# Two-layer graph network with block attention, feed-forward, memory retrieval and normalisation

A Trainium2 kernel in Tile, and a series of changes to it. Each change is traced through the code, then its result is given.

The kernel first sorts the edges by node window: a counting loop, the code after it and a scatter loop fill `order` and `window` in DRAM, with 128 edge slots per tile and K tiles per block. Layer 0 then walks NB blocks of 512 nodes, and `weave` interleaves row gathers and one-hot matmuls, which add into `agg`, with eight-head attention whose result goes to `attn_d`. Three more loops apply the local network, the feed-forward network and the first normalisation; the first two keep their values in `agg`, and the third writes `xs_d[0]` and `nx_d[0]`. Layer 1 repeats aggregation, key-value retrieval and an update loop three times, with the last update writing `out`. Semaphores derived from the recorded reads and writes order the engines and DMAs, and each pool tag has a fixed number of slots that are reused once all accesses to the earlier tile are done.

## The inputs

The reference program's inputs, by name, type and shape:

~~~text
x: float32 [32768, 128]
src: int32 [524288]
dst: int32 [524288]
L0_gnn_eps: float32 []
L0_gnn_W_loc1: float32 [128, 256]
L0_gnn_b_loc1: float32 [256]
L0_gnn_W_loc2: float32 [256, 128]
L0_gnn_b_loc2: float32 [128]
L0_gnn_g1: float32 [128]
L0_gnn_beta1: float32 [128]
L0_gnn_Wq: float32 [128, 128]
L0_gnn_bq: float32 [128]
L0_gnn_Wk: float32 [128, 128]
L0_gnn_bk: float32 [128]
L0_gnn_Wv: float32 [128, 128]
L0_gnn_bv: float32 [128]
L0_gnn_Wo: float32 [128, 128]
L0_gnn_bo: float32 [128]
L0_gnn_g2: float32 [128]
L0_gnn_beta2: float32 [128]
L0_gnn_Wf1: float32 [128, 256]
L0_gnn_bf1: float32 [256]
L0_gnn_Wf2: float32 [256, 128]
L0_gnn_bf2: float32 [128]
L0_gnn_g3: float32 [128]
L0_gnn_beta3: float32 [128]
L1_gnn_Wq: float32 [128, 128]
L1_gnn_bq: float32 [128]
L1_gnn_keys: float32 [512, 128]
L1_gnn_values: float32 [512, 128]
L1_gnn_ln_w: float32 [128]
L1_gnn_ln_b: float32 [128]
~~~

## The kernel

This version passes the check below.

~~~python
from contextlib import ExitStack
import concourse.bass as bass
import concourse.tile as tile
from concourse import mybir
from concourse.bass import ds
from concourse.masks import make_identity
from concourse._compat import with_exitstack
F32 = mybir.dt.float32
I32 = mybir.dt.int32
AF = mybir.ActivationFunctionType
OP = mybir.AluOpType
AX = mybir.AxisListType
DVE = mybir.EngineType.DVE
PSUM = bass.MemoryType.PSUM
P = 128
D = 128
BLK = 512
NCH = BLK // P
H = 8
DH = 16
EJ = 64
T_STEPS = 3
EPS = 1e-5
AHEAD = 2
UNROLL = 4
VECS = (
    "L0_gnn_b_loc2", "L0_gnn_g1", "L0_gnn_beta1", "L0_gnn_bq", "L0_gnn_bk", "L0_gnn_bv",
    "L0_gnn_bo", "L0_gnn_g2", "L0_gnn_beta2", "L0_gnn_bf2", "L0_gnn_g3", "L0_gnn_beta3",
    "L1_gnn_bq",
)
HALVES = ("L0_gnn_b_loc1", "L0_gnn_bf1")
@with_exitstack
def tile_gnn_resnorm(ctx: ExitStack, tc: tile.TileContext, a: dict, out: bass.AP):
    nc = tc.nc
    N = a["x"].shape[0]
    E = a["src"].shape[0]
    NB = N // BLK
    NW = N // P
    NT = E // P + NW
    K = NT // NB
    NE = E // (P * EJ)
    KEYS = a["keysT"].shape[1]
    assert NT % NB == 0 and N % BLK == 0 and E % (P * EJ) == 0 and KEYS == BLK
    def dram(name, shape, dt=F32):
        return nc.dram_tensor(name, shape, dt, kind="Internal").ap()
    order = {k: dram(f"order_{k}", (P * NT, 2), I32) for k in ("dst", "src")}
    window = {k: dram(f"window_{k}", (NB, K), I32) for k in ("dst", "src")}
    attn_d = dram("attn_d", (NB, P, BLK))
    part_d = dram("part_d", (N, D))
    xs_d = [dram(f"x_d{t}", (N, D)) for t in range(T_STEPS)]
    nx_d = [dram(f"nx_d{t}", (N, D)) for t in range(T_STEPS)]
    def block(t, i):
        return t.rearrange("(b c p) d -> b p c d", c=NCH, p=P)[ds(i, 1)].rearrange("o p c d -> (o p) c d")
    def one(ap):
        return ap.rearrange("p o d -> p (o d)")
    cp = ctx.enter_context(tc.tile_pool(name="consts", bufs=1))
    ident = cp.tile([P, P], F32, name="ident")
    make_identity(nc, ident)
    iota = cp.tile([P, P], F32, name="iota")
    nc.gpsimd.iota(iota, pattern=[[1, P]], base=0, channel_multiplier=0,
                   allow_small_or_imprecise_dtypes=True)
    lane = cp.tile([P, 1], I32, name="lane")
    nc.gpsimd.iota(lane, pattern=[[0, 1]], base=0, channel_multiplier=1)
    odd_i = cp.tile([P, 1], I32, name="odd_i")
    nc.vector.tensor_scalar(odd_i, lane, 4, 1, op0=OP.logical_shift_right, op1=OP.bitwise_and)
    odd = cp.tile([P, 1], F32, name="odd")
    nc.vector.tensor_copy(odd, odd_i)
    even = cp.tile([P, 1], F32, name="even")
    nc.vector.tensor_scalar(even, odd, -1.0, 1.0, op0=OP.mult, op1=OP.add)
    eps_c = cp.tile([P, 1], F32, name="eps_c")
    nc.vector.memset(eps_c, EPS)
    eps1 = cp.tile([P, 1], F32, name="eps1")
    nc.sync.dma_start(eps1, a["eps"])
    nc.vector.tensor_scalar(eps1, eps1, 1.0, None, op0=OP.add)
    vec = cp.tile([P, len(VECS)], F32, name="vec")
    nc.sync.dma_start(vec, a["vecs"])
    half = cp.tile([P, 2 * len(HALVES)], F32, name="half")
    nc.sync.dma_start(half, a["halves"])
    v = {n: vec[:, k:k + 1] for k, n in enumerate(VECS)}
    b1 = [half[:, k:k + 1] for k in range(2)]
    bf1 = [half[:, 2 + k:3 + k] for k in range(2)]
    ln_w = cp.tile([P, D], F32, name="ln_w")
    ln_b = cp.tile([P, D], F32, name="ln_b")
    for t, n in ((ln_w, "ln_w"), (ln_b, "ln_b")):
        nc.sync.dma_start(t, bass.AP(tensor=a[n].tensor, offset=a[n].offset, ap=[[0, P], [1, D]]))
    w = {}
    for n in ("Wq", "Wk", "Wv", "Wo", "WqT"):
        w[n] = cp.tile([P, D], F32, name=f"w_{n}")
        nc.scalar.dma_start(w[n], a[n])
    for n in ("W_loc1", "Wf1"):
        w[n] = cp.tile([P, 2 * D], F32, name=f"w_{n}")
        nc.scalar.dma_start(w[n], a[n])
    for n in ("W_loc2", "Wf2"):
        w[n] = cp.tile([P, 2, D], F32, name=f"w_{n}")
        nc.scalar.dma_start(w[n], a[n].rearrange("(c p) d -> p c d", p=P))
    keysT = cp.tile([P, KEYS], F32, name="keysT")
    nc.scalar.dma_start(keysT, a["keysT"])
    values = cp.tile([P, NCH, D], F32, name="values")
    nc.scalar.dma_start(values, a["values"].rearrange("(c p) d -> p c d", p=P))
    dinv = cp.tile([P, NW], F32, name="dinv")
    dinv01 = cp.tile([P, NW], F32, name="dinv01")
    stats_u = cp.tile([P, NB, 6], F32, name="stats_u")
    stats_w = cp.tile([P, NB, 6], F32, name="stats_w")
    stats_v = cp.tile([P, NB, 6], F32, name="stats_v")
    def edges(name, i):
        return a[name].rearrange("(i p j) -> i p j", p=P, j=EJ)[ds(i, 1)].rearrange("o p j -> (o p) j")
    with tc.tile_pool(name="so1", bufs=1) as sp, tc.tile_pool(name="so2", bufs=2) as wp, \
            tc.tile_pool(name="so_ps", bufs=2, space=PSUM) as pp:
        fill = sp.tile([P, K, 2], I32, name="fill")
        nc.vector.memset(fill[:, :, 0:1], 0)
        nc.vector.memset(fill[:, :, 1:2], P)
        for k in ("dst", "src"):
            nc.sync.dma_start(
                order[k].rearrange("(p b k) c -> p b (k c)", p=P, b=NB),
                fill.rearrange("p k c -> p (k c)")[:, None, :].to_broadcast([P, NB, 2 * K]))
        iotaw = sp.tile([P, NW], F32, name="iotaw")
        nc.gpsimd.iota(iotaw, pattern=[[1, NW]], base=0, channel_multiplier=0,
                       allow_small_or_imprecise_dtypes=True)
        before = sp.tile([P, P], F32, name="before")
        lane_f = sp.tile([P, 1], F32, name="lane_f")
        nc.vector.tensor_copy(lane_f, lane)
        nc.vector.tensor_scalar(before, iota, lane_f, None, op0=OP.is_gt)
        ones = sp.tile([P, max(P, NW)], F32, name="ones")
        nc.vector.memset(ones, 1.0)
        count, base = {}, {}
        for k in ("dst", "src"):
            count[k] = sp.tile([P, NW], F32, name=f"count_{k}")
            nc.vector.memset(count[k], 0.0)
        def load_edges(i):
            raw, win = {}, {}
            for k, q in (("dst", nc.sync), ("src", nc.scalar)):
                raw[k] = wp.tile([P, EJ], I32, name=f"raw_{k}")
                q.dma_start(raw[k], edges(k, i))
            for k in ("dst", "src"):
                wi = wp.tile([P, EJ], I32, name=f"wi_{k}")
                nc.vector.tensor_scalar(wi, raw[k], 7, None, op0=OP.logical_shift_right)
                win[k] = wp.tile([P, EJ], F32, name=f"win_{k}")
                nc.vector.tensor_copy(win[k], wi)
            return raw, win
        with tc.For_i(0, NE, 1) as i:
            raw, win = load_edges(i)
            for j in range(EJ):
                for k in ("dst", "src"):
                    nc.vector.scalar_tensor_tensor(count[k], iotaw, win[k][:, j:j + 1], count[k],
                                                   op0=OP.is_equal, op1=OP.add)
        NP = min(P, NW)
        C = NT // NP
        tval = sp.tile([NP, C], F32, name="tval")
        nc.gpsimd.iota(tval, pattern=[[1, C]], base=0, channel_multiplier=C,
                       allow_small_or_imprecise_dtypes=True)
        for k in ("dst", "src"):
            pre = pp.tile([P, NW], F32, name="pre")
            nc.tensor.matmul(pre, before, count[k], start=True, stop=True)
            tot = pp.tile([P, NW], F32, name="tot")
            nc.tensor.matmul(tot, ones[:, :P], count[k], start=True, stop=True)
            nt_i = wp.tile([P, NW], I32, name="nt_i")
            nc.vector.tensor_scalar(nt_i, tot, float(P - 1), None, op0=OP.add)
            nc.vector.tensor_scalar(nt_i, nt_i, 7, None, op0=OP.logical_shift_right)
            nt = wp.tile([P, NW], F32, name="nt")
            nc.vector.tensor_copy(nt, nt_i)
            tend = wp.tile([P, NW], F32, name="tend")
            nc.vector.tensor_tensor_scan(tend, ones[:, :NW], nt, 0.0, op0=OP.mult, op1=OP.add)
            first = wp.tile([P, NW], F32, name="first")
            nc.vector.tensor_sub(first, tend, nt)
            base[k] = sp.tile([P, NW], F32, name=f"base_{k}")
            nc.vector.scalar_tensor_tensor(base[k], first, float(P), pre, op0=OP.mult, op1=OP.add)
            wid = wp.tile([NP, C], F32, name="wid")
            for c in range(C):
                scr = wp.tile([P, NW], F32, name="scr")
                nc.vector.tensor_scalar(scr[:NP], tend[:NP], tval[:, c:c + 1], None, op0=OP.is_le,
                                        op1=OP.add, accum_out=wid[:, c:c + 1])
            wid_i = wp.tile([NP, C], I32, name="wid_i")
            nc.vector.tensor_scalar(wid_i, wid, float(NW - 1), None, op0=OP.min)
            nc.sync.dma_start(window[k].rearrange("b k -> (b k)").rearrange("(p c) -> p c", p=NP), wid_i)
        with tc.For_i(0, NE, 1) as i:
            raw, win = load_edges(i)
            pay, pos = {}, {}
            for k, o in (("dst", "src"), ("src", "dst")):
                pay[k] = wp.tile([P, EJ, 2], I32, name=f"pay_{k}")
                nc.vector.tensor_copy(pay[k][:, :, 0], raw[o])
                nc.vector.tensor_scalar(pay[k][:, :, 1], raw[k], P - 1, None, op0=OP.bitwise_and)
                pos[k] = wp.tile([P, EJ], F32, name=f"pos_{k}")
            HJ = EJ // 4
            for h in range(4):
                for j in range(h * HJ, (h + 1) * HJ):
                    for k in ("dst", "src"):
                        scr = wp.tile([P, NW], F32, name="scr")
                        nc.vector.scalar_tensor_tensor(scr, iotaw, win[k][:, j:j + 1], base[k],
                                                       op0=OP.is_equal, op1=OP.mult,
                                                       accum_out=pos[k][:, j:j + 1])
                        nc.vector.scalar_tensor_tensor(base[k], iotaw, win[k][:, j:j + 1], base[k],
                                                       op0=OP.is_equal, op1=OP.add)
                for k in ("dst", "src"):
                    sl = slice(h * HJ, (h + 1) * HJ)
                    pi = wp.tile([P, HJ], I32, name=f"pi_{k}")
                    nc.vector.tensor_copy(pi, pos[k][:, sl])
                    ti = wp.tile([P, HJ], I32, name=f"ti_{k}")
                    nc.vector.tensor_scalar(ti, pi, 7, None, op0=OP.logical_shift_right)
                    nc.vector.tensor_scalar(pi, pi, P - 1, None, op0=OP.bitwise_and)
                    slot = wp.tile([P, HJ], I32, name=f"slot_{k}")
                    nc.vector.scalar_tensor_tensor(slot, pi, float(NT), ti, op0=OP.mult, op1=OP.add)
                    for j in range(HJ):
                        s = nc.gpsimd.indirect_dma_start(
                            out=order[k], out_offset=bass.IndirectOffsetOnAxis(ap=slot[:, j:j + 1], axis=0),
                            in_=pay[k][:, h * HJ + j, :], in_offset=None)
                        tc.declare_no_dep(s.ins, group=f"scatter_{k}", reason="every edge has its own slot")
                        tc.add_to_no_dep_group(f"scatter_{k}", s.ins)
    def blocks(n):
        n = min(n, NB)
        with tc.For_i(0, NB // n, 1) as turn:
            for u in range(n):
                yield turn * n + u
    def segment_tiles(i, key, table, agg, wp, g_tiles, pp, width):
        ch = wp.tile([P, K, 2], I32, name="ch")
        nc.sync.dma_start(ch, order[key].rearrange("(p t) c -> p t c", p=P)[:, ds(i * K, K), :])
        wt = wp.tile([1, K], I32, name="wt")
        nc.sync.dma_start(wt, window[key][ds(i, 1)])
        loc = wp.tile([P, K], F32, name="loc")
        nc.vector.tensor_copy(loc, ch[:, :, 1])
        state = {}
        def step(k):
            g = k % 4
            if g == 0:
                n = min(4, K - k)
                oh = wp.tile([P, 4, P], F32, name="oh", bufs=3)
                nc.vector.tensor_tensor(oh[:, :n], iota[:, None, :].to_broadcast([P, n, P]),
                                        loc[:, k:k + n].unsqueeze(2).to_broadcast([P, n, P]), OP.is_equal)
                _, ws = nc.values_load_multi_w_load_instructions(
                    wt[0:1, k:k + n], engines=[DVE], min_val=0, max_val=NW - 1,
                    skip_runtime_bounds_check_because="clamped to the last window where it is computed")
                state.update(oh=oh, ws=ws)
            rows = g_tiles[k % len(g_tiles)]
            nc.gpsimd.indirect_dma_start(out=rows[:, :D], out_offset=None, in_=table,
                                         in_offset=bass.IndirectOffsetOnAxis(ap=ch[:, k, 0:1], axis=0))
            ps = pp.tile([P, width], F32, name="seg")
            nc.tensor.matmul(ps, state["oh"][:, g, :], rows[:, :width], start=True, stop=True)
            dst = one(agg[:, ds(state["ws"][g], 1), :])
            nc.vector.tensor_tensor(dst, dst, ps, OP.add)
        return [lambda k=k: step(k) for k in range(K)]
    def weave(steps, rounds):
        done = 0
        for r, f in enumerate(rounds):
            f()
            upto = (r + 1) * len(steps) // len(rounds)
            for s in steps[done:upto]:
                s()
            done = upto
    def transpose_block(pp, src, name):
        ps = pp.tile([P, NCH, P], F32, name="tr")
        for c in range(NCH):
            nc.tensor.transpose(ps[:, c, :], src[:, c, :], ident)
        return ps.rearrange("p c n -> p (c n)")
    def softmax_rows(wp, s, sums):
        nm = wp.tile([P, 1], F32, name="nm", bufs=4)
        nc.vector.tensor_reduce(nm, s, AX.X, OP.max, negate=True)
        pr = wp.tile([P, BLK], F32, name="pr", bufs=AHEAD + 2)
        nc.scalar.activation(pr, s, AF.Exp, bias=nm, accum_out=sums)
        return pr
    def transposed(pp, pr, pt):
        ps = pp.tile([P, NCH, P], F32, name="tr")
        for c in range(NCH):
            nc.tensor.transpose(ps[:, c, :], pr[:, c * P:(c + 1) * P], ident)
        nc.scalar.copy(pt, ps)
    def layer_norm(wp, y, o, scale=None, shift=None):
        st = wp.tile([P, NCH, 6], F32, name="ln_st")
        mv = wp.tile([P, NCH, 2], F32, name="ln_mv")
        for c in range(NCH):
            nc.vector.bn_stats(st[:, c, :], y[:, c, :])
            nc.vector.bn_aggr(mv[:, c, :], st[:, c, :])
        rs = wp.tile([P, NCH], F32, name="ln_rs")
        nc.scalar.activation(rs, mv[:, :, 1], AF.Sqrt, bias=eps_c)
        nc.vector.reciprocal(rs, rs)
        for c in range(NCH):
            nc.vector.tensor_scalar(o[:, c, :], y[:, c, :], mv[:, c, 0:1], rs[:, c:c + 1],
                                    op0=OP.subtract, op1=OP.mult)
        if scale is not None:
            nc.vector.tensor_mul(o, o, scale[:, None, :].to_broadcast([P, NCH, D]))
            nc.vector.tensor_add(o, o, shift[:, None, :].to_broadcast([P, NCH, D]))
    def bn_coefs(stats, g, b, name):
        mv = cp.tile([P, 2], F32, name=f"mv_{name}")
        nc.vector.bn_aggr(mv, stats.rearrange("p b s -> p (b s)"))
        s = cp.tile([P, 1], F32, name=f"s_{name}")
        nc.scalar.activation(s, mv[:, 1:2], AF.Sqrt, bias=eps_c)
        nc.vector.reciprocal(s, s)
        nc.vector.tensor_mul(s, s, g)
        c = cp.tile([P, 1], F32, name=f"c_{name}")
        nc.vector.tensor_mul(c, mv[:, 0:1], s)
        nc.vector.tensor_sub(c, b, c)
        return s, c
    def mlp(wp, pp, hT, w1, bias1, w2, extra=None):
        act = wp.tile([P, 2, BLK], F32, name="act")
        for c in range(2):
            ps = pp.tile([P, BLK], F32, name="mm")
            nc.tensor.matmul(ps, w1[:, c * D:(c + 1) * D], hT, start=True, stop=True)
            nc.scalar.activation(act[:, c, :], ps, AF.Relu, bias=bias1[c])
        ps = pp.tile([P, BLK], F32, name="mm")
        for c in range(2):
            nc.tensor.matmul(ps, w2[:, c, :], act[:, c, :], start=(c == 0), stop=(c == 1))
        return ps
    def gather_tiles(pool, width):
        tiles = [pool.tile([P, width], F32, name=f"rows{k}") for k in range(8)]
        if width > D:
            for t in tiles:
                nc.vector.memset(t[:, D:], 1.0)
        return tiles
    with tc.tile_pool(name="l0", bufs=1) as bp:
        agg = bp.tile([P, NW, D + 1], F32, name="agg0")
        nc.vector.memset(agg, 0.0)
        def acols(i):
            return agg[:, ds(i * NCH, NCH), 0:D]
        with tc.tile_pool(name="l0g", bufs=1) as gp, tc.tile_pool(name="l0w", bufs=2) as wp, \
                tc.tile_pool(name="l0_tr", bufs=2, space=PSUM) as p_tr, \
                tc.tile_pool(name="l0_s", bufs=3, space=PSUM) as p_s, \
                tc.tile_pool(name="l0_o", bufs=1, space=PSUM) as p_o, \
                tc.tile_pool(name="l0_seg", bufs=2, space=PSUM) as p_g:
            g_tiles = gather_tiles(gp, D + 1)
            vz = gp.tile([P, NCH, H // 2, 4, DH], F32, name="vz")
            nc.vector.memset(vz, 0.0)
            for i in blocks(2):
                xb = wp.tile([P, NCH, D], F32, name="xb")
                nc.sync.dma_start(xb, block(a["x"], i))
                steps = segment_tiles(i, "dst", a["x"], agg, wp, g_tiles, p_g, D + 1)
                t = {}
                def project():
                    ps = transpose_block(p_tr, xb, "x")
                    t["xT"] = xT = wp.tile([P, BLK], F32, name="xT", bufs=1)
                    nc.scalar.copy(xT, ps)
                    ps = p_s.tile([P, BLK], F32, name="s")
                    nc.tensor.matmul(ps, w["Wq"], xT, start=True, stop=True)
                    t["q"] = wp.tile([P, BLK], F32, name="qT", bufs=1)
                    nc.vector.tensor_scalar(t["q"], ps, v["L0_gnn_bq"], DH ** -0.5, op0=OP.add, op1=OP.mult)
                    ps = p_s.tile([P, BLK], F32, name="s")
                    nc.tensor.matmul(ps, w["Wk"], xT, start=True, stop=True)
                    t["k"] = []
                    for n, m in (("ke", even), ("ko", odd)):
                        kt = wp.tile([P, BLK], F32, name=n, bufs=1)
                        nc.vector.tensor_scalar(kt, ps, v["L0_gnn_bk"], m, op0=OP.add, op1=OP.mult)
                        t["k"].append(kt)
                    ps = p_s.tile([P, NCH, D], F32, name="s")
                    for c in range(NCH):
                        nc.tensor.matmul(ps[:, c, :], xT[:, c * P:(c + 1) * P], w["Wv"], start=True, stop=True)
                    for o in range(2):
                        nc.scalar.copy(vz[:, :, :, 3 * o, :],
                                       ps.rearrange("p c (s o e) -> p c s o e", o=2, e=DH)[:, :, :, o, :])
                    t["o"] = p_o.tile([P, BLK], F32, name="o")
                probs = {}
                def scores(h, qc):
                    r0 = 32 * (h // 2)
                    s = p_s.tile([P, BLK], F32, name="s")
                    nc.tensor.matmul(s, t["q"][r0:r0 + 32, qc * P:(qc + 1) * P],
                                     t["k"][h % 2][r0:r0 + 32, :], start=True, stop=True)
                    sums = wp.tile([P, 1], F32, name="sums", bufs=4)
                    pr = softmax_rows(wp, s, sums)
                    nc.vector.reciprocal(sums, sums)
                    nc.vector.tensor_scalar(pr, pr, sums, None, op0=OP.mult)
                    probs[h, qc] = pr
                def attend(h, qc):
                    if qc == 0:
                        t["pt"] = wp.tile([P, NCH, NCH, P], F32, name="pth")
                    pt = t["pt"]
                    transposed(p_tr, probs.pop((h, qc)), pt[:, :, qc, :])
                    if qc == NCH - 1:
                        for c in range(NCH):
                            s, o = divmod(h, 2)
                            nc.tensor.matmul(t["o"][32 * s:32 * s + 32, :],
                                             vz[:, c, s, 2 * o:2 * o + 2, :].rearrange("p z e -> p (z e)"),
                                             pt[:, c].rearrange("p q n -> p (q n)"),
                                             start=(o == 0 and c == 0), stop=(o == 1 and c == NCH - 1))
                def finish():
                    oT = wp.tile([P, BLK], F32, name="oT", bufs=1)
                    nc.scalar.activation(oT, t["o"], AF.Identity, bias=v["L0_gnn_bv"])
                    ps = p_s.tile([P, BLK], F32, name="s")
                    nc.tensor.matmul(ps, w["Wo"], oT, start=True, stop=True)
                    wT = wp.tile([P, BLK], F32, name="wT", bufs=1)
                    nc.vector.scalar_tensor_tensor(wT, ps, v["L0_gnn_bo"], t["xT"], op0=OP.add, op1=OP.add)
                    nc.vector.bn_stats(one(stats_w[:, ds(i, 1), :]), wT)
                    nc.scalar.dma_start(attn_d[ds(i, 1)].rearrange("o p n -> (o p) n"), wT)
                pairs = [(h, qc) for h in range(H) for qc in range(NCH)]
                rounds = [project]
                for r in range(len(pairs) + AHEAD):
                    if r < len(pairs):
                        rounds.append(lambda r=r: scores(*pairs[r]))
                    if r >= AHEAD:
                        rounds.append(lambda r=r: attend(*pairs[r - AHEAD]))
                weave(steps, rounds + [finish])
        with tc.tile_pool(name="deg", bufs=1) as wp:
            deg = agg[:, :, D]
            some = wp.tile([P, NW], F32, name="some")
            nc.vector.tensor_scalar(some, deg, 1.0, None, op0=OP.min)
            sq = wp.tile([P, NW], F32, name="sq")
            nc.vector.tensor_scalar(sq, deg, 1.0, None, op0=OP.max)
            nc.scalar.activation(sq, sq, AF.Sqrt)
            nc.vector.reciprocal(sq, sq)
            nc.vector.tensor_mul(dinv, sq, some)
            nc.vector.tensor_scalar(dinv01, dinv, 0.1, None, op0=OP.mult)
        with tc.tile_pool(name="gin_w", bufs=2) as wp, tc.tile_pool(name="gin_tr", bufs=2, space=PSUM) as p_tr, \
                tc.tile_pool(name="gin_mm", bufs=4, space=PSUM) as p_mm:
            for i in blocks(UNROLL):
                xb = wp.tile([P, NCH, D], F32, name="xb")
                nc.sync.dma_start(xb, block(a["x"], i))
                hn = wp.tile([P, NCH, D], F32, name="hn")
                nc.vector.scalar_tensor_tensor(hn, xb, eps1, acols(i), op0=OP.mult, op1=OP.add)
                ps = transpose_block(p_tr, xb, "x")
                xT = wp.tile([P, BLK], F32, name="xT")
                nc.vector.tensor_copy(xT, ps)
                ps = transpose_block(p_tr, hn, "h")
                hT = wp.tile([P, BLK], F32, name="hT")
                nc.scalar.copy(hT, ps)
                ps = mlp(wp, p_mm, hT, w["W_loc1"], b1, w["W_loc2"])
                uT = wp.tile([P, BLK], F32, name="uT")
                nc.vector.scalar_tensor_tensor(uT, ps, v["L0_gnn_b_loc2"], xT, op0=OP.add, op1=OP.add)
                nc.vector.bn_stats(one(stats_u[:, ds(i, 1), :]), uT)
                nc.scalar.copy(acols(i), uT.rearrange("p (c n) -> p c n", n=P))
        s1, c1 = bn_coefs(stats_u, v["L0_gnn_g1"], v["L0_gnn_beta1"], "1")
        s2, c2 = bn_coefs(stats_w, v["L0_gnn_g2"], v["L0_gnn_beta2"], "2")
        c12 = cp.tile([P, 1], F32, name="c12")
        nc.vector.tensor_add(c12, c1, c2)
        with tc.tile_pool(name="ffn_w", bufs=2) as wp, tc.tile_pool(name="ffn_mm", bufs=4, space=PSUM) as p_mm:
            for i in blocks(UNROLL):
                wT = wp.tile([P, BLK], F32, name="wT")
                nc.sync.dma_start(wT, attn_d[ds(i, 1)].rearrange("o p n -> (o p) n"))
                hb = wp.tile([P, BLK], F32, name="hb")
                nc.scalar.activation(hb, wT, AF.Identity, bias=c12, scale=s2)
                hT = wp.tile([P, BLK], F32, name="hT")
                nc.vector.scalar_tensor_tensor(hT.rearrange("p (c n) -> p c n", n=P), acols(i), s1,
                                               hb.rearrange("p (c n) -> p c n", n=P), op0=OP.mult, op1=OP.add)
                ps = mlp(wp, p_mm, hT, w["Wf1"], bf1, w["Wf2"])
                vT = wp.tile([P, BLK], F32, name="vT")
                nc.vector.scalar_tensor_tensor(vT, ps, v["L0_gnn_bf2"], hT, op0=OP.add, op1=OP.add)
                nc.vector.bn_stats(one(stats_v[:, ds(i, 1), :]), vT)
                nc.scalar.copy(acols(i), vT.rearrange("p (c n) -> p c n", n=P))
        s3, c3 = bn_coefs(stats_v, v["L0_gnn_g3"], v["L0_gnn_beta3"], "3")
        with tc.tile_pool(name="n0_w", bufs=2) as wp, tc.tile_pool(name="n0_tr", bufs=2, space=PSUM) as p_tr:
            for i in blocks(UNROLL):
                xb = wp.tile([P, NCH, D], F32, name="xb")
                nc.sync.dma_start(xb, block(a["x"], i))
                rT = wp.tile([P, NCH, P], F32, name="rT")
                nc.scalar.activation(rT, acols(i), AF.Identity, bias=c3, scale=s3)
                ps = p_tr.tile([P, NCH, D], F32, name="tr")
                for c in range(NCH):
                    nc.tensor.transpose(ps[:, c, :], rT[:, c, :], ident)
                y = wp.tile([P, NCH, D], F32, name="y")
                nc.vector.tensor_add(y, xb, ps)
                x1 = wp.tile([P, NCH, D], F32, name="x1")
                layer_norm(wp, y, x1)
                nc.sync.dma_start(block(xs_d[0], i), x1)
                nx = wp.tile([P, NCH, D], F32, name="nx")
                nc.vector.tensor_tensor(nx, x1, dinv[:, ds(i * NCH, NCH)].unsqueeze(2).to_broadcast([P, NCH, D]),
                                        OP.mult)
                nc.scalar.dma_start(block(nx_d[0], i), nx)
    with tc.tile_pool(name="l1", bufs=1) as bp:
        agg = bp.tile([P, NW, D], F32, name="agg1")
        for step_t in range(T_STEPS):
            last = step_t == T_STEPS - 1
            nc.vector.memset(agg, 0.0)
            with tc.tile_pool(name=f"l1g{step_t}", bufs=1) as gp, tc.tile_pool(name=f"l1w{step_t}", bufs=2) as wp, \
                    tc.tile_pool(name=f"l1_tr{step_t}", bufs=2, space=PSUM) as p_tr, \
                    tc.tile_pool(name=f"l1_s{step_t}", bufs=2, space=PSUM) as p_s, \
                    tc.tile_pool(name=f"l1_o{step_t}", bufs=1, space=PSUM) as p_o, \
                    tc.tile_pool(name=f"l1_seg{step_t}", bufs=3, space=PSUM) as p_g:
                g_tiles = gather_tiles(gp, D)
                for i in blocks(2):
                    xb = wp.tile([P, NCH, D], F32, name="xb")
                    nc.sync.dma_start(xb, block(xs_d[step_t], i))
                    steps = segment_tiles(i, "src", nx_d[step_t], agg, wp, g_tiles, p_g, D)
                    t = {}
                    def project():
                        ps = transpose_block(p_tr, xb, "x")
                        xT = wp.tile([P, BLK], F32, name="xT")
                        nc.scalar.copy(xT, ps)
                        ps = p_s.tile([P, BLK], F32, name="s")
                        nc.tensor.matmul(ps, w["WqT"], xT, start=True, stop=True)
                        t["q"] = wp.tile([P, BLK], F32, name="qT")
                        nc.scalar.activation(t["q"], ps, AF.Identity, bias=v["L1_gnn_bq"])
                        t["part"] = wp.tile([P, NCH, D], F32, name="part")
                    def retrieve(c):
                        s = p_s.tile([P, BLK], F32, name="s")
                        nc.tensor.matmul(s, t["q"][:, c * P:(c + 1) * P], keysT, start=True, stop=True)
                        sums = wp.tile([P, 1], F32, name="sums", bufs=4)
                        pr = softmax_rows(wp, s, sums)
                        pt = wp.tile([P, NCH, P], F32, name="pt", bufs=3)
                        transposed(p_tr, pr, pt)
                        o = p_o.tile([P, D], F32, name="o")
                        for k in range(NCH):
                            nc.tensor.matmul(o, pt[:, k, :], values[:, k, :], start=(k == 0), stop=(k == NCH - 1))
                        rec = wp.tile([P, 1], F32, name="rec", bufs=4)
                        nc.vector.reciprocal(rec, sums)
                        ret = wp.tile([P, D], F32, name="ret")
                        nc.vector.tensor_scalar(ret, o, rec, 0.5, op0=OP.mult, op1=OP.mult)
                        nc.vector.scalar_tensor_tensor(t["part"][:, c, :], xb[:, c, :], 0.4, ret,
                                                       op0=OP.mult, op1=OP.add)
                        if c == NCH - 1:
                            nc.scalar.dma_start(block(part_d, i), t["part"])
                    weave(steps, [project] + [lambda c=c: retrieve(c) for c in range(NCH)])
            with tc.tile_pool(name=f"up_w{step_t}", bufs=2) as wp:
                for i in blocks(UNROLL):
                    part = wp.tile([P, NCH, D], F32, name="part")
                    nc.sync.dma_start(part, block(part_d, i))
                    if last:
                        x1 = wp.tile([P, NCH, D], F32, name="x1")
                        nc.scalar.dma_start(x1, block(xs_d[0], i))
                    xn = wp.tile([P, NCH, D], F32, name="xn")
                    nc.vector.tensor_tensor(
                        xn, agg[:, ds(i * NCH, NCH), :],
                        dinv01[:, ds(i * NCH, NCH)].unsqueeze(2).to_broadcast([P, NCH, D]), OP.mult)
                    nc.vector.tensor_add(xn, xn, part)
                    if not last:
                        nc.sync.dma_start(block(xs_d[step_t + 1], i), xn)
                        nx = wp.tile([P, NCH, D], F32, name="nx")
                        nc.vector.tensor_tensor(
                            nx, xn, dinv[:, ds(i * NCH, NCH)].unsqueeze(2).to_broadcast([P, NCH, D]), OP.mult)
                        nc.scalar.dma_start(block(nx_d[step_t + 1], i), nx)
                        continue
                    x2 = wp.tile([P, NCH, D], F32, name="x2")
                    layer_norm(wp, xn, x2, ln_w, ln_b)
                    nc.vector.tensor_add(x2, x2, x1)
                    o = wp.tile([P, NCH, D], F32, name="o")
                    layer_norm(wp, x2, o)
                    nc.sync.dma_start(block(out, i), o)
def kernel(**inputs):
    import numpy as _np
    import concourse.bacc as _bacc
    from concourse.bass_utils import run_bass_kernel_spmd as _run
    g = {k: _np.asarray(t) for k, t in inputs.items()}
    flat = {
        "x": g["x"], "src": g["src"], "dst": g["dst"],
        "eps": _np.broadcast_to(g["L0_gnn_eps"], (P, 1)),
        "vecs": _np.stack([g[n] for n in VECS], axis=1),
        "halves": _np.concatenate([g[n].reshape(2, P).T for n in HALVES], axis=1),
        "ln_w": g["L1_gnn_ln_w"], "ln_b": g["L1_gnn_ln_b"],
        "WqT": g["L1_gnn_Wq"].T, "keysT": g["L1_gnn_keys"].T, "values": g["L1_gnn_values"],
    }
    for n in ("Wq", "Wk", "Wv", "Wo", "W_loc1", "W_loc2", "Wf1", "Wf2"):
        flat[n] = g[f"L0_gnn_{n}"]
    nc = _bacc.Bacc("TRN2", target_bir_lowering=False, num_devices=1)
    arrays, args = {}, {}
    for name, t in flat.items():
        t = _np.ascontiguousarray(t)
        arrays[f"in_{name}"] = t
        args[name] = nc.dram_tensor(f"in_{name}", t.shape, mybir.dt.from_np(t.dtype), kind="ExternalInput").ap()
    out = nc.dram_tensor("out_0", g["x"].shape, F32, kind="ExternalOutput").ap()
    with tile.TileContext(nc) as tc:
        tile_gnn_resnorm(tc, args, out)
    r = _run(nc, [arrays], core_ids=[0])
    return r.results[0]["out_0"]
~~~

## The check

Each version is built for the chip and then run in the instruction-level simulator with its race detector on. The run must end, and the outputs must be finite and agree with the reference within bounds. A version can fail by a data race (a PSUM bank conflict among them), a semaphore race, a deadlock, NaN or inf, wrong values, a read of memory that it has not written, or a refusal by the build. The simulator fills memory that was never written with NaN and refuses most reads of bytes that still belong to an earlier tile. Tile gives a tile its slot at its first write; tiles of one tag take their slots in the order in which the code first writes them, while other ready work may be reordered; a deadlock over slots is found when the kernel is built.

## Change 1, to the kernel above

This one passes the check and is taken as given; some later changes start from it.

~~~diff
--- before.py
+++ after.py
@@ -371,7 +371,7 @@
                     nc.scalar.activation(oT, t["o"], AF.Identity, bias=v["L0_gnn_bv"])
                     ps = p_s.tile([P, BLK], F32, name="s")
                     nc.tensor.matmul(ps, w["Wo"], oT, start=True, stop=True)
-                    wT = wp.tile([P, BLK], F32, name="wT", bufs=1)
+                    wT = wp.tile([P, BLK], F32, name="wT")
                     nc.vector.scalar_tensor_tensor(wT, ps, v["L0_gnn_bo"], t["xT"], op0=OP.add, op1=OP.add)
                     nc.vector.bn_stats(one(stats_w[:, ds(i, 1), :]), wT)
                     nc.scalar.dma_start(attn_d[ds(i, 1)].rearrange("o p n -> (o p) n"), wT)
@@ -395,7 +395,7 @@
             nc.vector.tensor_scalar(dinv01, dinv, 0.1, None, op0=OP.mult)
         with tc.tile_pool(name="gin_w", bufs=2) as wp, tc.tile_pool(name="gin_tr", bufs=2, space=PSUM) as p_tr, \
                 tc.tile_pool(name="gin_mm", bufs=4, space=PSUM) as p_mm:
-            for i in blocks(UNROLL):
+            with tc.For_i(0, NB, 1) as i:
                 xb = wp.tile([P, NCH, D], F32, name="xb")
                 nc.sync.dma_start(xb, block(a["x"], i))
                 hn = wp.tile([P, NCH, D], F32, name="hn")
~~~

## Change 2, to the kernel above

~~~diff
--- before.py
+++ after.py
@@ -459,7 +459,7 @@
                     tc.tile_pool(name=f"l1_o{step_t}", bufs=1, space=PSUM) as p_o, \
                     tc.tile_pool(name=f"l1_seg{step_t}", bufs=3, space=PSUM) as p_g:
                 g_tiles = gather_tiles(gp, D)
-                for i in blocks(2):
+                with tc.For_i(0, NB, 1) as i:
                     xb = wp.tile([P, NCH, D], F32, name="xb")
                     nc.sync.dma_start(xb, block(xs_d[step_t], i))
                     steps = segment_tiles(i, "src", nx_d[step_t], agg, wp, g_tiles, p_g, D)
@@ -493,7 +493,7 @@
                             nc.scalar.dma_start(block(part_d, i), t["part"])
                     weave(steps, [project] + [lambda c=c: retrieve(c) for c in range(NCH)])
             with tc.tile_pool(name=f"up_w{step_t}", bufs=2) as wp:
-                for i in blocks(UNROLL):
+                with tc.For_i(0, NB, 1) as i:
                     part = wp.tile([P, NCH, D], F32, name="part")
                     nc.sync.dma_start(part, block(part_d, i))
                     if last:
~~~

The change replaces `blocks(2)` and `blocks(UNROLL)` in the second layer with `tc.For_i(0, NB, 1)`, one block per turn. Two things are to be checked: whether every block of `part_d` and every window of `agg` is complete before the update loop reads them, and whether the `continue` under `if not last`, now bound to `for step_t`, skips nothing that the step needs.

`weave` gets five rounds here, `project` and four `retrieve` calls; in the last, `upto` equals `len(steps)`, so all K steps run each turn. They read tiles `ds(i * K, K)` of `order["src"]`, and NB turns cover NB * K = NT tiles. `retrieve(3)` stores `t["part"]` to block `i`, so NB turns store NB blocks. A window can receive sums in any turn, but the update loop follows the whole first loop, and its reads of `agg` and `part_d` wait for the recorded writers. For the stores that wait is for the full count of 16, which the Trainium skill's page "DMA: Bandwidth & Descriptors" gives as the only value meaning that all data landed. Both are complete.

The `continue` stands after the stores to `xs_d[step_t + 1]` and `nx_d[step_t + 1]`. It leaves `tc.For_i` and the `up_w` pool through their normal exits, so the traced body still runs NB turns. The lines it passes over, from `x2` to `block(out, i)`, belong to step 2 alone, and nothing in the `step_t` body follows them. Steps 0 and 1 lose nothing.

Verdict: it passes the check.

Result: the version passed the check.

## Change 3, on top of change 1

~~~diff
--- before.py
+++ after.py
@@ -339,10 +339,10 @@
                     ps = p_s.tile([P, NCH, D], F32, name="s")
                     for c in range(NCH):
                         nc.tensor.matmul(ps[:, c, :], xT[:, c * P:(c + 1) * P], w["Wv"], start=True, stop=True)
-                    for o in range(2):
-                        nc.scalar.copy(vz[:, :, :, 3 * o, :],
-                                       ps.rearrange("p c (s o e) -> p c s o e", o=2, e=DH)[:, :, :, o, :])
-                    t["o"] = p_o.tile([P, BLK], F32, name="o")
+                    t["v"] = wp.tile([P, NCH, D], F32, name="v", bufs=1)
+                    nc.vector.tensor_copy(t["v"], ps)
+                    t["o"] = p_o.tile([P, NCH, H, DH], F32, name="o")
+                    t["sums"] = wp.tile([P, NCH, H], F32, name="sums")
                 probs = {}
                 def scores(h, qc):
                     r0 = 32 * (h // 2)
@@ -371,7 +371,7 @@
                     nc.scalar.activation(oT, t["o"], AF.Identity, bias=v["L0_gnn_bv"])
                     ps = p_s.tile([P, BLK], F32, name="s")
                     nc.tensor.matmul(ps, w["Wo"], oT, start=True, stop=True)
-                    wT = wp.tile([P, BLK], F32, name="wT")
+                    wT = wp.tile([P, BLK], F32, name="wT", bufs=1)
                     nc.vector.scalar_tensor_tensor(wT, ps, v["L0_gnn_bo"], t["xT"], op0=OP.add, op1=OP.add)
                     nc.vector.bn_stats(one(stats_w[:, ds(i, 1), :]), wT)
                     nc.scalar.dma_start(attn_d[ds(i, 1)].rearrange("o p n -> (o p) n"), wT)
@@ -395,7 +395,7 @@
             nc.vector.tensor_scalar(dinv01, dinv, 0.1, None, op0=OP.mult)
         with tc.tile_pool(name="gin_w", bufs=2) as wp, tc.tile_pool(name="gin_tr", bufs=2, space=PSUM) as p_tr, \
                 tc.tile_pool(name="gin_mm", bufs=4, space=PSUM) as p_mm:
-            with tc.For_i(0, NB, 1) as i:
+            for i in blocks(UNROLL):
                 xb = wp.tile([P, NCH, D], F32, name="xb")
                 nc.sync.dma_start(xb, block(a["x"], i))
                 hn = wp.tile([P, NCH, D], F32, name="hn")
@@ -416,7 +416,7 @@
         c12 = cp.tile([P, 1], F32, name="c12")
         nc.vector.tensor_add(c12, c1, c2)
         with tc.tile_pool(name="ffn_w", bufs=2) as wp, tc.tile_pool(name="ffn_mm", bufs=4, space=PSUM) as p_mm:
-            for i in blocks(UNROLL):
+            with tc.For_i(0, NB, 1) as i:
                 wT = wp.tile([P, BLK], F32, name="wT")
                 nc.sync.dma_start(wT, attn_d[ds(i, 1)].rearrange("o p n -> (o p) n"))
                 hb = wp.tile([P, BLK], F32, name="hb")
~~~

The change copies the projected values into a new tile `t["v"]` instead of `vz`, reshapes `t["o"]`, adds `t["sums"]`, restores `wT` and the GIN loop, and rolls the FFN loop. Two things are to be checked: whether the `vz` that `attend` multiplies by holds the current block's values, and whether the new shape of `t["o"]` suits its uses in `attend` and `finish`.

After this diff the only line that writes `vz` is `nc.vector.memset(vz, 0.0)`. The projected values go to `t["v"]`, which no line reads, so the matmuls in `attend` would multiply by zeros and the attention sum would be zero: wrong values, though finite. The new `t["o"]` has 4 * 8 * 16 = 512 fp32 columns, one 2 KiB bank as with `[P, BLK]`; its uses stand in `attend` and `finish`, which are later rounds than the ones below.

What decides is the new line `t["sums"] = wp.tile([P, NCH, H], F32, name="sums")`. It names no `bufs`, so in `l0w` the tag `sums` gets the pool's two slots. `weave` calls `project` as round 0 and `scores(0, 0)` as round 1. There `sums = wp.tile([P, 1], F32, name="sums", bufs=4)` asks the same pool for the same tag with four slots. Tiles of one tag share one set of slots, so the tag cannot have both two and four. The request is refused while the kernel is being traced, before `attend` is reached and before the zeros in `vz` could be simulated.

Verdict: the build refuses it.

Result: the version was refused by the build.

~~~text
AssertionError: In a pool, same tags must have the same bufs, align_bytes and offset, but bufs 4 != 2 or align_bytes 32 != 32 or offset None != None for sums
  line 385, in tile_gnn_resnorm: weave(steps, rounds + [finish])
  line 243, in weave: f()
  line 382, in <lambda>: rounds.append(lambda r=r: scores(*pairs[r]))
  line 352, in scores: sums = wp.tile([P, 1], F32, name="sums", bufs=4)
~~~

## Change 4, on top of change 1

~~~diff
--- before.py
+++ after.py
@@ -371,7 +371,7 @@
                     nc.scalar.activation(oT, t["o"], AF.Identity, bias=v["L0_gnn_bv"])
                     ps = p_s.tile([P, BLK], F32, name="s")
                     nc.tensor.matmul(ps, w["Wo"], oT, start=True, stop=True)
-                    wT = wp.tile([P, BLK], F32, name="wT")
+                    wT = wp.tile([P, BLK], F32, name="wT", bufs=1)
                     nc.vector.scalar_tensor_tensor(wT, ps, v["L0_gnn_bo"], t["xT"], op0=OP.add, op1=OP.add)
                     nc.vector.bn_stats(one(stats_w[:, ds(i, 1), :]), wT)
                     nc.scalar.dma_start(attn_d[ds(i, 1)].rearrange("o p n -> (o p) n"), wT)
@@ -395,7 +395,7 @@
             nc.vector.tensor_scalar(dinv01, dinv, 0.1, None, op0=OP.mult)
         with tc.tile_pool(name="gin_w", bufs=2) as wp, tc.tile_pool(name="gin_tr", bufs=2, space=PSUM) as p_tr, \
                 tc.tile_pool(name="gin_mm", bufs=4, space=PSUM) as p_mm:
-            with tc.For_i(0, NB, 1) as i:
+            for i in blocks(UNROLL):
                 xb = wp.tile([P, NCH, D], F32, name="xb")
                 nc.sync.dma_start(xb, block(a["x"], i))
                 hn = wp.tile([P, NCH, D], F32, name="hn")
@@ -431,7 +431,7 @@
                 nc.scalar.copy(acols(i), vT.rearrange("p (c n) -> p c n", n=P))
         s3, c3 = bn_coefs(stats_v, v["L0_gnn_g3"], v["L0_gnn_beta3"], "3")
         with tc.tile_pool(name="n0_w", bufs=2) as wp, tc.tile_pool(name="n0_tr", bufs=2, space=PSUM) as p_tr:
-            for i in blocks(UNROLL):
+            with tc.For_i(0, NB, 1) as i:
                 xb = wp.tile([P, NCH, D], F32, name="xb")
                 nc.sync.dma_start(xb, block(a["x"], i))
                 rT = wp.tile([P, NCH, P], F32, name="rT")
~~~

The change returns `wT` in `finish` to one slot and the GIN loop to `blocks(UNROLL)`, and makes the loop that writes `xs_d[0]` and `nx_d[0]` run one block per turn. Two things are to be checked: whether the single `wT` slot is rewritten only after its store to `attn_d` has finished, and whether the rolled loop writes every block of `xs_d[0]` and `nx_d[0]`.

`wT` is written by `nc.vector.scalar_tensor_tensor`, then read by `nc.vector.bn_stats` and by the `nc.scalar.dma_start` into `attn_d`. With `bufs=1`, the two blocks of a `blocks(2)` turn share one slot. The second block's first write waits for the release of the first `wT`, which depends on both readers; for the store this means its full completion count of 16, the value at which the Trainium skill's page "DMA: Bandwidth & Descriptors" says all data has landed. The first store needs only its own `wT`, so no circle of waits arises, and the pool is 2 KiB per partition smaller than in the version it starts from.

`tc.For_i(0, NB, 1)` gives `i` each value from 0 to NB - 1 once. The body stores `x1` to `block(xs_d[0], i)` and `nx` to `block(nx_d[0], i)`, 512 rows each, and NB * 512 = N rows. It reads windows `ds(i * NCH, NCH)` of `agg` and `dinv`, and NB * 4 = NW. The body has no `continue` and traces each of its tags within its slots, so every block is written, and layer 1's loads and gathers wait for these recorded stores.

Verdict: it passes the check.

Result: the version passed the check.

## Change 5, on top of change 4

~~~diff
--- before.py
+++ after.py
@@ -416,7 +416,7 @@
         c12 = cp.tile([P, 1], F32, name="c12")
         nc.vector.tensor_add(c12, c1, c2)
         with tc.tile_pool(name="ffn_w", bufs=2) as wp, tc.tile_pool(name="ffn_mm", bufs=4, space=PSUM) as p_mm:
-            for i in blocks(UNROLL):
+            with tc.For_i(0, NB, 1) as i:
                 wT = wp.tile([P, BLK], F32, name="wT")
                 nc.sync.dma_start(wT, attn_d[ds(i, 1)].rearrange("o p n -> (o p) n"))
                 hb = wp.tile([P, BLK], F32, name="hb")
~~~

The change makes the feed-forward loop run one block per turn with `tc.For_i(0, NB, 1)` instead of `blocks(UNROLL)`. Two things are to be checked: whether each turn reads `acols(i)` into `hT` before `vT` is copied over the same columns, and whether `stats_v` has an entry for every block before `bn_coefs` aggregates it.

In one turn `nc.vector.scalar_tensor_tensor` reads `acols(i)` and writes `hT`. `mlp` multiplies `hT` by `w["Wf1"]`, applies Relu into `act`, and multiplies by `w["Wf2"]` into `ps`; `vT` is built from `ps` and `hT`, and `nc.scalar.copy(acols(i), vT...)` comes last. The copy needs `vT`, which needs `ps`, which needs `hT`, so the read of `acols(i)` has finished by data dependence alone. Different turns touch disjoint windows `i * 4` to `i * 4 + 3`. Each turn makes three `mm` tiles against four slots, so no slot wait closes a circle.

`nc.vector.bn_stats` writes `stats_v[:, ds(i, 1), :]`, one entry of six values per turn. The loop has NB turns and `stats_v` has NB entries, so each is written once. `bn_coefs(stats_v, ...)` stands after the loop and its `bn_aggr` reads the whole tile. Both run on VectorE, where the Trainium skill's page "VectorE: DVE Perf Modes" says the drain does not make a read after write safe; the recorded dependency on `stats_v` supplies the semaphore. The aggregate sees every entry.

Verdict: it passes the check.

Result: the version passed the check.
